# Bias loads of the first layer as one DMA per head with one semaphore per slot, the mask step on the vector queue regrouped, and small clean-ups (rneg, add_row, values)

A Trainium2 kernel in raw Bass, reviewed for correctness before it was run.

## The reference

~~~python
import numpy as np
import jax
import jax.numpy as jnp
def _softmax(x, axis=-1):
    return jax.nn.softmax(x, axis=axis)
def _gelu(x):
    return jax.nn.gelu(x, approximate=True)
def _silu(x):
    return jax.nn.silu(x)
def _sigmoid(x):
    return jax.nn.sigmoid(x)
def _layernorm(x, axis=-1, eps=1e-05):
    m = jnp.mean(x, axis=axis, keepdims=True)
    v = jnp.var(x, axis=axis, keepdims=True)
    return (x - m) / jnp.sqrt(v + eps)
def _scatter_add(tgt, idx, src, axis=0):
    return tgt.at[idx].add(src)
def _segment_sum(src, seg, n):
    return jax.ops.segment_sum(src, seg, n)
kernel_name = 'mk_cond_seq_d2_seqx_r4_638fbe'
def setup_inputs(seed: int=0):
    np.random.seed(seed)
    _w = jnp.asarray
    def _rec_inputs():
        import jax
        import jax.numpy as jnp
        _rk = jax.random.key(seed)
        x = -0.0005207 + 1.001 * jax.random.normal(jax.random.fold_in(_rk, 1), (4, 512, 256), jnp.float32)
        _lenS = 512 - jax.random.randint(jax.random.fold_in(_rk, 7), (4,), 0, max(1, 512 // 4) + 1, jnp.int32)
        _lenS2 = 512 - jax.random.randint(jax.random.fold_in(_rk, 8), (4,), 0, max(1, 512 // 4) + 1, jnp.int32)
        itok_B_34_63 = jax.random.randint(jax.random.fold_in(_rk, 12), (4,), 34, 64, jnp.int32)
        fside_Bx16xSxS_0 = -1.47943e-05 + 1.00017 * jax.random.normal(jax.random.fold_in(_rk, 13), (4, 16, 512, 512), jnp.float32)
        condB_gatescore = jax.random.uniform(jax.random.fold_in(_rk, 14), (4,), jnp.float32, 0.0, 0.581427)
        _validS = jnp.arange(512)[None, :] < _lenS[:, None]
        _validS2 = jnp.arange(512)[None, :] < _lenS2[:, None]
        _causal = jnp.tril(jnp.ones((512, 512), dtype=bool))
        mask_Bx1xSxS_bk0 = jnp.logical_not(jnp.broadcast_to(_validS[:, None, None, :], (4, 1, 512, 512)))
        return (x, itok_B_34_63, fside_Bx16xSxS_0, condB_gatescore, mask_Bx1xSxS_bk0)
    x, itok_B_34_63, fside_Bx16xSxS_0, condB_gatescore, mask_Bx1xSxS_bk0 = _rec_inputs()
    def _L0_cond_setup():
        import jax, jax.numpy as jnp
        import numpy as np
        import math
        D_MODEL = 256
        N_HEAD = 16
        HEAD_DIM = D_MODEL // N_HEAD
        D_FF = 1024
        NUM_STEPS = 100.0
        RESCALE = 4000.0
        EPS = 1e-05
        def _sin_emb(t):
            half = D_MODEL // 2
            x = t.astype(jnp.float32) / NUM_STEPS * RESCALE
            freqs = jnp.exp(jnp.arange(half, dtype=jnp.float32) * (-math.log(10000.0) / (half - 1)))
            e = x[:, None] * freqs[None, :]
            return jnp.concatenate([jnp.sin(e), jnp.cos(e)], axis=-1)
        def _ln(x):
            m = jnp.mean(x, axis=-1, keepdims=True)
            v = jnp.var(x, axis=-1, keepdims=True)
            return (x - m) / jnp.sqrt(v + EPS)
        def _gelu2(x):
            return x * jax.nn.sigmoid(1.702 * x)
        key = jax.random.key(seed)
        ks = jax.random.split(key, 24)
        B, S, D, F = (4, 128, D_MODEL, D_FF)
        std = 0.02
        inp = {'src': jax.random.normal(ks[0], (B, S, D), dtype=jnp.float32), 'src_mask': jax.random.randint(ks[1], (B, 1, S, S), 0, 2).astype(bool), 'timestep': jax.random.randint(ks[2], (B,), 0, 100, dtype=jnp.int32), 'attention_bias': jax.random.normal(ks[3], (B, N_HEAD, S, S), dtype=jnp.float32), 'W_ada': jax.random.normal(ks[4], (D, 2 * D), dtype=jnp.float32) * std, 'b_ada': jnp.zeros((2 * D,), dtype=jnp.float32), 'Wq': jax.random.normal(ks[5], (D, D), dtype=jnp.float32) * std, 'bq': jnp.zeros((D,), dtype=jnp.float32), 'Wk': jax.random.normal(ks[6], (D, D), dtype=jnp.float32) * std, 'bk': jnp.zeros((D,), dtype=jnp.float32), 'Wv': jax.random.normal(ks[7], (D, D), dtype=jnp.float32) * std, 'bv': jnp.zeros((D,), dtype=jnp.float32), 'Wo': jax.random.normal(ks[8], (D, D), dtype=jnp.float32) * std, 'bo': jnp.zeros((D,), dtype=jnp.float32), 'W1': jax.random.normal(ks[9], (D, F), dtype=jnp.float32) * std, 'b1': jnp.zeros((F,), dtype=jnp.float32), 'W2': jax.random.normal(ks[10], (F, D), dtype=jnp.float32) * std, 'b2': jnp.zeros((D,), dtype=jnp.float32), 'g2': jnp.ones((D,), dtype=jnp.float32), 'beta2': jnp.zeros((D,), dtype=jnp.float32)}
        return inp
    _L0_cond_all = _L0_cond_setup()
    _L0_cond_in = {k: v for k, v in _L0_cond_all.items() if k in ('W_ada', 'b_ada', 'Wq', 'bq', 'Wk', 'bk', 'Wv', 'bv', 'Wo', 'bo', 'W1', 'b1', 'W2', 'b2', 'g2', 'beta2')}
    del _L0_cond_all
    def _L1_cond_setup():
        import jax, jax.numpy as jnp
        import numpy as np
        D_MODEL = 256
        N_HEADS = 16
        D_HEAD = D_MODEL // N_HEADS
        D_FF = 1024
        EPS = 1e-05
        def layernorm(x, gamma, beta):
            mu = jnp.mean(x, axis=-1, keepdims=True)
            var = jnp.var(x, axis=-1, keepdims=True)
            return (x - mu) * jax.lax.rsqrt(var + EPS) * gamma + beta
        key = jax.random.key(seed)
        ks = jax.random.split(key, 16)
        B, T = (4, 512)
        s = 1.0 / np.sqrt(D_MODEL)
        sf = 1.0 / np.sqrt(D_FF)
        return {'x': jax.random.normal(ks[0], (B, T, D_MODEL), jnp.float32), 'gate_score': jax.random.uniform(ks[1], (B,), jnp.float32), 'Wq': jax.random.normal(ks[2], (D_MODEL, D_MODEL), jnp.float32) * s, 'bq': jnp.zeros((D_MODEL,), jnp.float32), 'Wk': jax.random.normal(ks[3], (D_MODEL, D_MODEL), jnp.float32) * s, 'bk': jnp.zeros((D_MODEL,), jnp.float32), 'Wv': jax.random.normal(ks[4], (D_MODEL, D_MODEL), jnp.float32) * s, 'bv': jnp.zeros((D_MODEL,), jnp.float32), 'Wo': jax.random.normal(ks[5], (D_MODEL, D_MODEL), jnp.float32) * s, 'bo': jnp.zeros((D_MODEL,), jnp.float32), 'W1': jax.random.normal(ks[6], (D_MODEL, D_FF), jnp.float32) * s, 'b1': jnp.zeros((D_FF,), jnp.float32), 'W2': jax.random.normal(ks[7], (D_FF, D_MODEL), jnp.float32) * sf, 'b2': jnp.zeros((D_MODEL,), jnp.float32), 'gamma1': jnp.ones((D_MODEL,), jnp.float32), 'beta1': jnp.zeros((D_MODEL,), jnp.float32), 'gamma2': jnp.ones((D_MODEL,), jnp.float32), 'beta2': jnp.zeros((D_MODEL,), jnp.float32)}
    _L1_cond_all = _L1_cond_setup()
    _L1_cond_in = {k: v for k, v in _L1_cond_all.items() if k in ('Wq', 'bq', 'Wk', 'bk', 'Wv', 'bv', 'Wo', 'bo', 'W1', 'b1', 'W2', 'b2', 'gamma1', 'beta1', 'gamma2', 'beta2')}
    del _L1_cond_all
    return {'x': x, 'itok_B_34_63': itok_B_34_63, 'fside_Bx16xSxS_0': fside_Bx16xSxS_0, 'condB_gatescore': condB_gatescore, 'mask_Bx1xSxS_bk0': mask_Bx1xSxS_bk0, 'L0_cond_W_ada': _L0_cond_in['W_ada'], 'L0_cond_b_ada': _L0_cond_in['b_ada'], 'L0_cond_Wq': _L0_cond_in['Wq'], 'L0_cond_bq': _L0_cond_in['bq'], 'L0_cond_Wk': _L0_cond_in['Wk'], 'L0_cond_bk': _L0_cond_in['bk'], 'L0_cond_Wv': _L0_cond_in['Wv'], 'L0_cond_bv': _L0_cond_in['bv'], 'L0_cond_Wo': _L0_cond_in['Wo'], 'L0_cond_bo': _L0_cond_in['bo'], 'L0_cond_W1': _L0_cond_in['W1'], 'L0_cond_b1': _L0_cond_in['b1'], 'L0_cond_W2': _L0_cond_in['W2'], 'L0_cond_b2': _L0_cond_in['b2'], 'L0_cond_g2': _L0_cond_in['g2'], 'L0_cond_beta2': _L0_cond_in['beta2'], 'L1_cond_Wq': _L1_cond_in['Wq'], 'L1_cond_bq': _L1_cond_in['bq'], 'L1_cond_Wk': _L1_cond_in['Wk'], 'L1_cond_bk': _L1_cond_in['bk'], 'L1_cond_Wv': _L1_cond_in['Wv'], 'L1_cond_bv': _L1_cond_in['bv'], 'L1_cond_Wo': _L1_cond_in['Wo'], 'L1_cond_bo': _L1_cond_in['bo'], 'L1_cond_W1': _L1_cond_in['W1'], 'L1_cond_b1': _L1_cond_in['b1'], 'L1_cond_W2': _L1_cond_in['W2'], 'L1_cond_b2': _L1_cond_in['b2'], 'L1_cond_gamma1': _L1_cond_in['gamma1'], 'L1_cond_beta1': _L1_cond_in['beta1'], 'L1_cond_gamma2': _L1_cond_in['gamma2'], 'L1_cond_beta2': _L1_cond_in['beta2']}
def reference(x, itok_B_34_63, fside_Bx16xSxS_0, condB_gatescore, mask_Bx1xSxS_bk0, L0_cond_W_ada, L0_cond_b_ada, L0_cond_Wq, L0_cond_bq, L0_cond_Wk, L0_cond_bk, L0_cond_Wv, L0_cond_bv, L0_cond_Wo, L0_cond_bo, L0_cond_W1, L0_cond_b1, L0_cond_W2, L0_cond_b2, L0_cond_g2, L0_cond_beta2, L1_cond_Wq, L1_cond_bq, L1_cond_Wk, L1_cond_bk, L1_cond_Wv, L1_cond_bv, L1_cond_Wo, L1_cond_bo, L1_cond_W1, L1_cond_b1, L1_cond_W2, L1_cond_b2, L1_cond_gamma1, L1_cond_beta1, L1_cond_gamma2, L1_cond_beta2):
    import jax
    import jax.numpy as jnp
    def _L0_cond_ref(src, src_mask, timestep, attention_bias, W_ada, b_ada, Wq, bq, Wk, bk, Wv, bv, Wo, bo, W1, b1, W2, b2, g2, beta2):
        import jax, jax.numpy as jnp
        import numpy as np
        import math
        D_MODEL = 256
        N_HEAD = 16
        HEAD_DIM = D_MODEL // N_HEAD
        D_FF = 1024
        NUM_STEPS = 100.0
        RESCALE = 4000.0
        EPS = 1e-05
        def _sin_emb(t):
            half = D_MODEL // 2
            x = t.astype(jnp.float32) / NUM_STEPS * RESCALE
            freqs = jnp.exp(jnp.arange(half, dtype=jnp.float32) * (-math.log(10000.0) / (half - 1)))
            e = x[:, None] * freqs[None, :]
            return jnp.concatenate([jnp.sin(e), jnp.cos(e)], axis=-1)
        def _ln(x):
            m = jnp.mean(x, axis=-1, keepdims=True)
            v = jnp.var(x, axis=-1, keepdims=True)
            return (x - m) / jnp.sqrt(v + EPS)
        def _gelu2(x):
            return x * jax.nn.sigmoid(1.702 * x)
        B, S, D = src.shape
        emb = jax.nn.silu(_sin_emb(timestep)) @ W_ada + b_ada
        scale, shift = jnp.split(emb[:, None, :], 2, axis=-1)
        x = _ln(src) * (1.0 + scale) + shift
        q = (x @ Wq + bq).reshape(B, S, N_HEAD, HEAD_DIM).transpose(0, 2, 1, 3)
        k = (x @ Wk + bk).reshape(B, S, N_HEAD, HEAD_DIM).transpose(0, 2, 1, 3)
        v = (x @ Wv + bv).reshape(B, S, N_HEAD, HEAD_DIM).transpose(0, 2, 1, 3)
        scores = jnp.einsum('bhqd,bhkd->bhqk', q / math.sqrt(HEAD_DIM), k)
        scores = scores + attention_bias
        scores = jnp.where(src_mask, -jnp.inf, scores.astype(jnp.float32))
        probs = jax.nn.softmax(scores, axis=-1).astype(v.dtype)
        ctx = jnp.einsum('bhqk,bhkd->bhqd', probs, v)
        ctx = ctx.transpose(0, 2, 1, 3).reshape(B, S, D)
        x = x + (ctx @ Wo + bo)
        h = _ln(x) * g2 + beta2
        ff = _gelu2(h @ W1 + b1) @ W2 + b2
        return x + ff
    def _L1_cond_ref(x, gate_score, Wq, bq, Wk, bk, Wv, bv, Wo, bo, W1, b1, W2, b2, gamma1, beta1, gamma2, beta2):
        import jax, jax.numpy as jnp
        import numpy as np
        D_MODEL = 256
        N_HEADS = 16
        D_HEAD = D_MODEL // N_HEADS
        D_FF = 1024
        EPS = 1e-05
        def layernorm(x, gamma, beta):
            mu = jnp.mean(x, axis=-1, keepdims=True)
            var = jnp.var(x, axis=-1, keepdims=True)
            return (x - mu) * jax.lax.rsqrt(var + EPS) * gamma + beta
        B, T, C = x.shape
        h = layernorm(x, gamma1, beta1)
        Q = (h @ Wq + bq).reshape(B, T, N_HEADS, D_HEAD).transpose(0, 2, 1, 3)
        K = (h @ Wk + bk).reshape(B, T, N_HEADS, D_HEAD).transpose(0, 2, 1, 3)
        V = (h @ Wv + bv).reshape(B, T, N_HEADS, D_HEAD).transpose(0, 2, 1, 3)
        scores = jnp.einsum('bhqd,bhkd->bhqk', Q, K) / np.sqrt(D_HEAD)
        causal = jnp.tril(jnp.ones((T, T), dtype=bool))
        scores = jnp.where(causal, scores, -jnp.inf)
        attn = jax.nn.softmax(scores, axis=-1)
        ctx = jnp.einsum('bhqk,bhkd->bhqd', attn, V)
        ctx = ctx.transpose(0, 2, 1, 3).reshape(B, T, C)
        attn_out = ctx @ Wo + bo
        x1 = x + attn_out
        h2 = layernorm(x1, gamma2, beta2)
        ff = jax.nn.gelu(h2 @ W1 + b1, approximate=False) @ W2 + b2
        x2 = x1 + ff
        g = gate_score[:, None, None]
        return x + g * (x2 - x)
    x = _L0_cond_ref(x, mask_Bx1xSxS_bk0, itok_B_34_63, fside_Bx16xSxS_0, L0_cond_W_ada, L0_cond_b_ada, L0_cond_Wq, L0_cond_bq, L0_cond_Wk, L0_cond_bk, L0_cond_Wv, L0_cond_bv, L0_cond_Wo, L0_cond_bo, L0_cond_W1, L0_cond_b1, L0_cond_W2, L0_cond_b2, L0_cond_g2, L0_cond_beta2)
    x = _L1_cond_ref(x, condB_gatescore, L1_cond_Wq, L1_cond_bq, L1_cond_Wk, L1_cond_bk, L1_cond_Wv, L1_cond_bv, L1_cond_Wo, L1_cond_bo, L1_cond_W1, L1_cond_b1, L1_cond_W2, L1_cond_b2, L1_cond_gamma1, L1_cond_beta1, L1_cond_gamma2, L1_cond_beta2)
    return x
_drawn_inputs = setup_inputs
def setup_inputs(seed=0):
    import zlib
    import numpy as np
    out = dict(_drawn_inputs(seed))
    spreads = {'L0_cond_b_ada': (0.0, 0.1),
     'L0_cond_bq': (0.0, 0.8),
     'L0_cond_bk': (0.0, 2.0),
     'L0_cond_bv': (0.0, 0.275),
     'L0_cond_bo': (0.0, 0.1),
     'L0_cond_b1': (0.0, 0.1),
     'L0_cond_b2': (0.0, 0.1),
     'L0_cond_g2': (1.0, 0.6),
     'L0_cond_beta2': (0.0, 0.768),
     'L1_cond_bq': (0.0, 0.8),
     'L1_cond_bk': (0.0, 2.0),
     'L1_cond_bv': (0.0, 0.355),
     'L1_cond_bo': (0.0, 0.383),
     'L1_cond_b1': (0.0, 0.648),
     'L1_cond_b2': (0.0, 0.462),
     'L1_cond_gamma1': (1.0, 0.6),
     'L1_cond_beta1': (0.0, 0.334),
     'L1_cond_gamma2': (1.0, 0.58),
     'L1_cond_beta2': (0.0, 0.63)}
    factors = {'fside_Bx16xSxS_0': 8.0, 'L0_cond_Wq': 8.0, 'L0_cond_Wk': 8.0, 'L0_cond_Wv': 3.067}
    for name, (base, spread) in spreads.items():
        noise = np.random.default_rng([zlib.crc32(name.encode()), seed]).standard_normal(out[name].shape)
        drawn = base * np.exp(spread * noise) if base else spread * noise
        out[name] = jnp.asarray(drawn.astype(out[name].dtype))
    for name, factor in factors.items():
        out[name] = (out[name] * factor).astype(out[name].dtype)
    return out
~~~

## The kernel before

This version passed the check below.

Parts that the change does not touch are left out, as marked.

~~~python
from contextlib import ExitStack
import numpy as np
import concourse.bass as bass
from concourse import mybir
F32 = mybir.dt.float32
BF16 = mybir.dt.bfloat16
U8 = mybir.dt.uint8
I32 = mybir.dt.int32
ALU = mybir.AluOpType
ACT = mybir.ActivationFunctionType
AX_X = mybir.AxisListType.X
P = 128
B, S, D = 4, 512, 256
H, DH, F = 16, 16, 1024
T = S // P
C = D // P
FC = F // P
G = 4
NG = H // G
QW = 32
PARTS = 3
Q_ROLE = [0, 0, 1, 0, 2, 1]
K_ROLE = [0, 1, 0, 2, 0, 1]
ROWS = DH * len(Q_ROLE)
SHIFT = ROWS + PARTS
QSCALE = DH ** -0.5
EPS = 1e-5
BIG = 1e37
GELU_K = 1.702
NUM_STEPS, RESCALE = 100.0, 4000.0
ROUND = 12582912.0
TWO_PI_HI, TWO_PI_MID = 6.28125, 0.0019350051879882812
TWO_PI_LO = float(2 * np.pi - TWO_PI_HI - TWO_PI_MID)
PI_IN = 3.1415925
ROLES_IN = 16 * 2 * len(Q_ROLE)
FREE = 4
T1, QK, VV, OO, T2, F1, F2 = 0, 2, 6, 10, 14, 16, 24
FILLS = 28
# ... lines 39 to 43 left out
LEAD = 2 * G + 2
TWO_SETS = H - LEAD + 1
MAX_STEPS = (3, 6)
SLOTS = [G, G + 2]
def pool_tiles(h):
    return T if h < G else T - 1
def masked_by_pool(h):
# ... lines 51 to 63 left out
DRAINS = [{e: sum(drainer(l, d) == e for d in range(FILLS)) for e in "av"} for l in range(2)]
M_USES = [[("raw", 0), ("raw", 1), ("channels", 0), ("raw", 2), ("raw", 3), ("channels", 1)],
          [("max", 0), ("max", 1), ("max", 2), ("max", 3), ("raw", 0), ("raw", 1), ("channels", 0), ("raw", 2),
           ("raw", 3), ("channels", 1)]]
V_STEPS = [25, 30]
def two_layers(nc, a, out):
# ... lines 70 to 72 left out
    part_dram = nc.dram_tensor("part_dram", (2, PARTS, D, S), BF16, kind="Internal").ap()
    max_dram = nc.dram_tensor("max_dram", (NG, PARTS * G * T, P), BF16, kind="Internal").ap()
    bias_dram = a["fside_Bx16xSxS_0"].rearrange("b h (t p) k -> (b h) p t k", p=P)
    x_dram = a["x"].rearrange("b (t p) d -> b p t d", p=P)
    out_dram = out.rearrange("b (t p) d -> b p t d", p=P)
# ... lines 78 to 82 left out
    with ExitStack() as ctx:
        def sb(name, shape, dt=F32):
            return ctx.enter_context(nc.sbuf_tensor(name, shape, dt))
        def ps(name, shape, dt=F32):
            return ctx.enter_context(nc.psum_tensor(name, shape, dt))
        def sem(name):
            return ctx.enter_context(nc.semaphore(name))
        def sem2(name):
            return [sem(f"{name}{l}") for l in range(2)]
        wq, wk, wv, wo = ([sb(f"{n}{l}", [P, C, D]) for l in range(2)] for n in ("wq", "wk", "wv", "wo"))
        w1 = [sb(f"w1_{l}", [P, C, F]) for l in range(2)]
# ... lines 94 to 112 left out
        mask_u8 = sb("mask_u8", [P, T, S], U8)
        mask_neg = sb("mask_neg", [P, T, S])
        mask_row = sb("mask_row", [P, 3, T])
        xin, xh, xr, resb, x1, xl1 = (sb(n, [P, T, D]) for n in ("xin", "xh", "xr", "resb", "x1", "xl1"))
        yout = resb
        stats = sb("stats", [P, T, 6])
        mv = sb("mv", [P, T, 2])
        var_eps, rstd, neg_half = (sb(n, [P, T]) for n in ("var_eps", "rstd", "neg_half"))
        hT = sb("hT", [P, C, S])
        q6 = sb("q6", [P, H, S], BF16)
        k6 = sb("k6", [P, H, S], BF16)
        vx = sb("vx", [P, T, H, QW])
        bias = sb("bias", [P, G, T, S])
        rmax = sb("rmax", [P, H, T])
        rneg = sb("rneg", [P, 2, 2, G * T])
        mparts = sb("mparts", [P, 2, PARTS, G * T], BF16)
        mT = sb("mT", [PARTS * G * T, 2, P], BF16)
        craw = hT
        ctxn = x1
        ctxd = xh[:, :, :].rearrange("p (c a) n -> p c (a n)", c=C)
        inv_sum = sb("inv_sum", [P, T, G])
        work = sb("work", [P, G * T * S])
        prob = work[:, :].rearrange("p (g n) -> p g n", g=G)
        prob1 = work[:, 0:SLOTS[1] * 1280].rearrange("p (s n) -> p s n", n=1280)
        qkf = work[:, 0:2048].rearrange("p (x c n) -> p x c n", x=2, c=C)
        rem = work[:, 2048:4096].rearrange("p (x c n) -> p x c n", x=2, c=C)
        part = work[:, 4096:7168].bitcast(BF16).rearrange("p (x w c n) -> p x w c n", x=2, w=PARTS, c=C)
# ... lines 140 to 146 left out
        psC = ps("psC", [P, S])
        psM = ps("psM", [P, S])
        s_banks = [[psS[:, 0, :], psS[:, 1, :]], [psS[:, 0, :], psS[:, 1, :], psT[:, 3, :]]]
        def turned_halves(h):
            if h >= TWO_SETS and (h - TWO_SETS) % 2 == 0:
                return psS[:, :, :].rearrange("p a n -> p (a n)"), psT[:, 3, :]
            return psT[:, 0:2, :].rearrange("p a n -> p (a n)"), psT[:, 2, :]
        weights_in, ada_w_in, consts_in = sem("weights_in"), sem("ada_w_in"), sem("consts_in")
        made = sem("made")
        embed, embed_act, ada_filled, ada_ready = (sem(n) for n in ("embed", "embed_act", "ada_filled", "ada_ready"))
        small_ready = sem("small_ready")
        x_in, mask_in, mask_ready, xin_used = sem("x_in"), sem("mask_in"), sem("mask_ready"), sem("xin_used")
        bias_in = [[sem(f"bias_in{s}_{half}") for half in range(2)] for s in range(G)]
        bias_masked, bias_masked_v, subbed_v, subbed_a = sem("bias_masked"), sem("bias_masked_v"), sem("subbed_v"), sem("subbed_a")
        v_step, measured = sem2("v_step"), sem2("measured")
        stats_ready, rstd_ready, norm_ready = sem2("stats_ready"), sem2("rstd_ready"), sem2("norm_ready")
        res_ready = sem2("res_ready")
        filled, drained_a, drained_v = sem2("filled"), sem2("drained_a"), sem2("drained_v")
        parts_ready, parts_out = sem2("parts_ready"), sem2("parts_out")
        roles_in = [[sem(f"roles_in{l}_{c}") for c in range(C)] for l in range(2)]
        s_filled, s_drained = sem2("s_filled"), sem2("s_drained")
        t_filled, exped = sem2("t_filled"), sem2("exped")
        pv_done = sem2("pv_done")
        raw_ready, raw_turned, ctx_normed = sem2("raw_ready"), sem2("raw_turned"), sem2("ctx_normed")
        ctx_turned, ctx_ready = sem2("ctx_turned"), sem2("ctx_ready")
        mparts_ready, m_filled, m_drained = sem("mparts_ready"), sem("m_filled"), sem("m_drained")
        m_out = sem("m_out")
        m_rows = [sem(f"m_rows{g}") for g in range(2)]
        sig_ready = sem("sig_ready")
        y_ready, y_out = sem("y_ready"), sem("y_out")
        N_W, N_C, N_MADE, N_EMBED, N_SMALL = 16 * 12, 16 * 19, 9, 15, 5 + B
        def wait_drained(eng, l, b, d):
# ... lines 179 to 183 left out
        class Target:
            def __init__(self, eng, sem, first, step):
                self.eng, self.sem, self.step = eng, sem, step
                self.reg = eng.alloc_register()
                eng.reg_mov(self.reg, first)
            def wait(self, value):
                if isinstance(value, int):
                    self.eng.wait_ge(self.sem, value)
                else:
                    self.eng.wait_ge(self.sem, self.reg)
                    self.eng.reg_add(self.reg, self.reg, self.step)
        block = ctx.enter_context(nc.Block())
        @block.sync
        def _(sp):
            def col(v, n):
                return v.rearrange("(c p) -> p c", p=P)[:, 0:n]
            def row_all(v, n):
                return v.rearrange("(a n) -> a n", a=1).to_broadcast([P, n])
            def load_first():
                sp.dma_start(xin[:, :, :], x_dram[0]).then_inc(x_in, 16)
                sp.dma_start(mask_u8[:, :, :], mask_dram[0]).then_inc(mask_in, 16)
            def load_bias(b, h):
                for half in range(2):
                    tiles = slice(half * T // 2, (half + 1) * T // 2)
                    sp.dma_start(bias[:, h % G, tiles, :], bias_dram[b * H + h][:, tiles, :]).then_inc(bias_in[h % G][half], 16)
            load_first()
            sp.dma_start(wada, par[0]["W_ada"].rearrange("(c p) n -> p c n", p=P)).then_inc(ada_w_in, 16)
            sp.dma_start(bada, row_all(par[0]["b_ada"], 2 * D)).then_inc(ada_w_in, 16)
            sp.dma_start(step_i[:, :], a["itok_B_34_63"].rearrange("(a n) -> a n", a=1).to_broadcast([P, B])).then_inc(ada_w_in, 16)
            sp.dma_start(freq[:, :], freq_dram).then_inc(ada_w_in, 16)
            sp.dma_start(gate[:, :, 0], row_all(a["condB_gatescore"], B)).then_inc(consts_in, 16)
            n = 16
            for l in range(2):
                loads = [(bqk[l][:, 0, :], col(par[l]["bq"], C)), (bqk[l][:, 1, :], col(par[l]["bk"], C)),
                         (b1[l][:, :], col(par[l]["b1"], FC)), (gb2[l][:, 0, :], col(gam[l], C)),
                         (gb2[l][:, 1, :], col(bet[l], C)), (bv_all[l][:, :], row_all(par[l]["bv"], D)),
                         (bo_all[l][:, :], row_all(par[l]["bo"], D)), (b2_all[l][:, :], row_all(par[l]["b2"], D))]
                if l:
                    loads += [(gb1[:, 0, :], col(par[1]["gamma1"], C)), (gb1[:, 1, :], col(par[1]["beta1"], C))]
                for dst, src in loads:
                    with nc.allow_non_contiguous_dma(reason="per-channel columns, once"):
                        sp.dma_start(dst, src).then_inc(consts_in, 16)
                    n += 16
            assert n == N_C
            for h in range(2):
                load_bias(0, h)
            n = 0
            for l in range(2):
                for dst, name in ((wq, "Wq"), (wk, "Wk"), (wv, "Wv"), (wo, "Wo"), (w1, "W1"), (w2, "W2")):
                    sp.dma_start(dst[l][:, :, :], par[l][name].rearrange("(c p) n -> p c n", p=P)).then_inc(weights_in, 16)
                    n += 16
            assert n == N_W
            for h in range(2, G):
                load_bias(0, h)
            def to_roles(l, b):
                for c in range(C):
                    if l:
                        sp.wait_ge(roles_in[0][c], FREE + (b + 1) * ROLES_IN)
                        sp.wait_ge(pv_done[0], FREE + (b + 1) * NG * T)
                    else:
                        sp.wait_ge(roles_in[1][c], FREE + b * ROLES_IN)
                        sp.wait_ge(pv_done[1], FREE + b * NG * T)
                    sp.wait_ge(parts_ready[l], b * C + c + 1)
                    for x in range(2):
                        sp.dma_start(part_dram[x].rearrange("w (c p) n -> c p w n", p=P)[c], part[:, x, :, c, :]).then_inc(parts_out[l], 16)
                    sp.wait_ge(parts_out[l], b * 32 * C + 32 * (c + 1))
                    for x, (dst, roles) in enumerate(((q6, Q_ROLE), (k6, K_ROLE))):
                        for r, w in enumerate(roles):
                            sp.dma_start(dst[r * DH:(r + 1) * DH, c * H // C:(c + 1) * H // C, :],
                                         part_dram[x, w, c * P:(c + 1) * P].rearrange("(h d) n -> d h n", d=DH)).then_inc(roles_in[l][c], 16)
            def max_rows(b, g):
                sp.wait_ge(m_drained, FREE + b * NG + g + 1)
                sp.dma_start(max_dram[g], mT[:, g % 2, :]).then_inc(m_out, 16)
                sp.wait_ge(m_out, b * 16 * NG + 16 * (g + 1))
                sp.dma_start(q6[ROWS:SHIFT, g * G:(g + 1) * G, :].rearrange("p h (t k) -> p (h t) k", k=P),
                             max_dram[g].rearrange("(w r) k -> w r k", w=PARTS)).then_inc(m_rows[g % 2], 16)
            def load_rows(b):
                sp.dma_start(xin[:, :, :], x_dram[b]).then_inc(x_in, 16)
                sp.dma_start(mask_u8[:, :, :], mask_dram[b]).then_inc(mask_in, 16)
            def reload(b, h):
                sp.wait_ge(t_filled[0], FREE + b * 2 * H + 2 * (h - G) + 2)
                load_bias(b, h)
            def batch(b, more):
                for h in range(G + 1, H):
                    reload(b, h)
                if more:
                    sp.wait_ge(mask_ready, FREE + b + 1)
                    load_rows(b + 1)
                to_roles(1, b)
                for g in range(NG):
                    max_rows(b, g)
                if more:
                    for h in range(G):
                        sp.wait_ge(t_filled[0], FREE + b * 2 * H + 2 * (H - G + h) + 2)
                        load_bias(b + 1, h)
                if more:
                    to_roles(0, b + 1)
# ... lines 281 to 290 left out
        def _(pool):
            from_free = [xin_used, mask_ready, m_drained, m_filled, y_out, bias_masked, *t_filled, *roles_in[0], *roles_in[1], *pv_done,
                         *drained_v, *s_drained, *raw_ready, *ctx_normed, *ctx_ready]
            for i, s in enumerate(from_free):
                pool.memset(free[:, i:i + 1], 0.0).then_inc(s, FREE)
            pool.memset(ident[:, :], 0.0).then_inc(made, 1)
            pool.memset(ident_b[:, :], 0.0).then_inc(made, 1)
            pool.memset(later_key[:, :], 0.0).then_inc(made, 1)
            pool.memset(later_key_t[:, :], 0.0).then_inc(made, 1)
            pool.memset(neg_half[:, :], -0.5).then_inc(made, 1)
            pool.wait_ge(made, 5)
            for m in (ident, ident_b):
                pool.affine_select(out=m[:, :], in_=m[:, :], compare_op=ALU.not_equal, fill=1.0, base=0,
                                   pattern=[[-1, P]], channel_multiplier=1).then_inc(made, 1)
            pool.affine_select(out=later_key[:, :], in_=later_key[:, :], compare_op=ALU.is_ge, fill=-BIG, base=0,
                               pattern=[[-1, P]], channel_multiplier=1).then_inc(made, 1)
            pool.affine_select(out=later_key_t[:, :], in_=later_key_t[:, :], compare_op=ALU.is_ge, fill=-BIG, base=0,
                               pattern=[[1, P]], channel_multiplier=-1).then_inc(made, 1)
            def inv_std(l, b, which):
                for t in range(T):
                    pool.wait_ge(stats_ready[l], b * 2 * T + which * T + t + 1)
                    pool.tensor_tensor(rstd[:, t:t + 1], var_eps[:, t:t + 1], neg_half[:, t:t + 1], ALU.pow).then_inc(rstd_ready[l], 1)
            def add_row(dst, src, row, ready, was=None):
                for t in range(T):
                    pool.tensor_tensor(dst[:, t, :], src[:, t, :], row[:, :], ALU.add).then_inc(ready, 1)
            def add_masks(b, heads):
                for h in heads:
                    if h == 0:
                        pool.wait_ge(mask_ready, FREE + b + 1)
                    for t in range(pool_tiles(h)):
                        if t % (T // 2) == 0:
                            pool.wait_ge(bias_in[h % G][2 * t // T], b * 16 * NG + 16 * (h // G + 1))
                        pool.tensor_tensor(bias[:, h % G, t, :], bias[:, h % G, t, :], mask_neg[:, t, :], ALU.add).then_inc(bias_masked, 1)
            def start_batch(b):
                inv_std(0, b, 0)
                add_masks(b, range(G))
            def batch(b, more):
                for l in range(2):
                    if l:
                        inv_std(1, b, 0)
                    if l == 0:
                        add_masks(b, range(G, H))
                    if l:
                        pool.wait_ge(drained_v[0], FREE + (b + 1) * DRAINS[0]["v"])
                    else:
                        pool.wait_ge(norm_ready[0], b * 2 * T + T)
                        pool.wait_ge(y_out, FREE + b * 16)
                    add_row(resb, xl1 if l else xr, bo_all[l], res_ready[l])
                    if l and more:
                        start_batch(b + 1)
                    inv_std(l, b, 1)
                    per = 8 + 4 * l
                    add_row(resb, x1, b2_all[l], res_ready[l])
                    if l:
                        for t in range(T):
                            pool.wait_ge(res_ready[1], b * per + 5 + t)
                            pool.tensor_tensor(resb[:, t, :], resb[:, t, :], xl1[:, t, :], ALU.subtract).then_inc(res_ready[1], 1)
            pool.wait_ge(consts_in, N_C)
            start_batch(0)
            with pool.Fori(0, B - 1) as b:
                batch(b, True)
            batch(B - 1, False)
        @block.scalar
        def _(act):
# ... lines 355 to 358 left out
            def out_of_bank(l, b, d, dst, scale, shift):
                act.wait_ge(filled[l], b * FILLS + d + 1)
                act.activation(dst, psT[:, d % 4, :], ACT.Identity, scale=scale, bias=shift).then_inc(drained_a[l], 1)
            def from_max(b, h, t):
                act.wait_ge(s_drained[0], FREE + b * H * T + h * T + t + 1)
                act.activation(bias[:, h % G, t, :], bias[:, h % G, t, :], ACT.Identity, scale=-1.0,
                               bias=rmax[:, h, t:t + 1]).then_inc(subbed_a, 1)
            def keep_context(l, b, g):
                act.wait_ge(pv_done[l], FREE + b * NG * T + T * (g + 1))
                if g >= 2:
                    act.wait_ge(raw_turned[l], b * NG + g - 1)
                act.activation(craw[:, g % 2, :], psC[:, :], ACT.Copy).then_inc(raw_ready[l], 1)
            def keep_channels(l, b, c):
                act.wait_ge(ctx_turned[l], b * C + c + 1)
                act.activation(ctxd[:, c, :], psM[:, :], ACT.Copy).then_inc(ctx_ready[l], 1)
            def exps(l, b, h, halves=(0, 1)):
                for p in halves:
# ... lines 376 to 379 left out
                    if l:
                        lo, n = (0, 896) if p == 0 else (896, 384)
                        src, dst = turned_halves(h)[p][:, 0:n], prob1[:, h % SLOTS[1], lo:lo + n]
                    else:
                        src, dst = psT[:, 2 * p:2 * p + 2, :].rearrange("p a n -> p (a n)"), prob[:, h % G, p * 1024:(p + 1) * 1024]
                    act.activation(dst, src, ACT.Exp, scale=1.0 if l else -1.0).then_inc(exped[l], 1)
            def max_out(b, g):
                act.wait_ge(m_filled, FREE + b * NG + g + 1)
# ... lines 388 to 400 left out
            def batch(b, more):
                for l in range(2):
# ... lines 403 to 445 left out
                    for f in range(FC):
                        d = F1 + f
                        act.wait_ge(filled[l], b * FILLS + d + 1)
                        if l:
                            act.activation(gT[:, f, :], psT[:, d % 4, :], ACT.Gelu, bias=b1[1][:, f:f + 1]).then_inc(drained_a[1], 1)
                        else:
                            if f >= 2:
                                wait_drained(act, 0, b, d - 2)
                            act.activation(sig[:, f % 2, :], psT[:, d % 4, :], ACT.Sigmoid, scale=GELU_K,
                                           bias=b1k[:, f:f + 1]).then_inc(sig_ready, 1)
                if more:
                    for h in range(G):
# ... lines 458 to 469 left out
        def _(pe):
# ... lines 471 to 481 left out
            def bank(l, b, d, more=False):
# ... lines 483 to 492 left out
                return psT[:, d % 4, :]
            def transposed(l, b, d, src, which, between=False):
                dst = [bank(l, b, d + c, between) for c in range(C)]
                for t in range(T):
# ... lines 497 to 501 left out
            def scores(l, b, h, t):
                i = h * T + t
                banks = s_banks[l]
                if i >= len(banks):
                    pe.wait_ge(s_drained[l], FREE + b * H * T + i - len(banks) + 1)
                elif l:
                    pe.wait_ge(s_drained[0], FREE + (b + 1) * H * T)
                else:
# ... lines 510 to 516 left out
            def half_free(l, b, h, p):
                if l and h == TWO_SETS:
                    pe.wait_ge(s_drained[1], FREE + (b + 1) * H * T)
                elif l and h > TWO_SETS:
                    pe.wait_ge(exped[l], b * 2 * H + 2 * (h - 2) + p + 1)
                elif h >= 1:
                    pe.wait_ge(exped[l], b * 2 * H + 2 * h + p - 1)
            def turn(b, h, kt):
# ... lines 525 to 532 left out
                for t in range(T):
                    mm = pe.transpose(psT[:, kt, t * P:(t + 1) * P], bias[:, h % G, t, kt * P:(kt + 1) * P], ident[:, :])
                if kt % 2:
                    mm.then_inc(t_filled[0], 1)
            def turned_scores(b, h, tiles):
                for kt in tiles:
                    n = S - kt * P
                    if kt % 2 == 0:
# ... lines 541 to 547 left out
            def bank_m_free(l, b, use):
# ... lines 549 to 551 left out
                if kind == "max":
                    pe.wait_ge(m_drained, FREE + b * NG + n + 1)
                elif kind == "raw":
                    pe.wait_ge(ctx_normed[l], FREE + b * NG + n + 1)
                else:
                    pe.wait_ge(ctx_ready[l], FREE + b * C + n + 1)
            def turn_context(l, b, g):
                bank_m_free(l, b, M_USES[l].index(("raw", g)))
                pe.wait_ge(raw_ready[l], FREE + b * NG + g + 1)
                for t in range(T):
                    mm = pe.transpose(psM[:, t * P:(t + 1) * P], craw[:, g % 2, t * P:(t + 1) * P], ident[:, :])
                mm.then_inc(raw_turned[l], 1)
            def turn_channels(l, b, c):
                bank_m_free(l, b, M_USES[l].index(("channels", c)))
                pe.wait_ge(ctx_normed[l], FREE + b * NG + 2 * c + 2)
                for t in range(T):
                    mm = pe.transpose(psM[:, t * P:(t + 1) * P], ctxn[:, t, c * P:(c + 1) * P], ident[:, :])
                mm.then_inc(ctx_turned[l], 1)
            def turn_max(b, g):
                bank_m_free(1, b, M_USES[1].index(("max", g)))
                mparts_target.wait(b * NG + g + 1)
                pe.transpose(psM[:, :].bitcast(BF16)[0:PARTS * G * T, 0:P], mparts[:, g % 2, :, :].rearrange("p w r -> p (w r)"), ident_b[:, :])\
                    .then_inc(m_filled, 1)
            def values(l, b, g, key_tiles=range(T)):
                if key_tiles[0]:
                    pass
                elif g:
                    pe.wait_ge(raw_ready[l], FREE + b * NG + g)
                elif l:
                    pe.wait_ge(raw_ready[0], FREE + (b + 1) * NG)
                else:
                    pe.wait_ge(raw_ready[1], FREE + b * NG)
                at = [0, 512, 896, 1152]
                for kt in key_tiles:
                    if kt % 2 == 0:
                        pe.wait_ge(exped[l], b * 2 * H + 2 * G * (g + 1) - 1 + kt // 2)
                    for j in range(G):
                        lo = kt * P if l else 0
                        rhs = prob1[:, (g * G + j) % SLOTS[1], at[kt]:at[kt] + S - lo] if l else prob[:, j, kt * S:(kt + 1) * S]
                        mm = pe.matmul(psC[j * QW:(j + 1) * QW, lo:S], vx[:, kt, g * G + j, :], rhs,
                                       start=kt == 0, stop=kt == T - 1)
                    mm.then_inc(pv_done[l], 1)
            def project_qk(l, b, chunks=range(C)):
                for n in chunks:
# ... lines 596 to 615 left out
            def batch(b, more):
                for l in range(2):
# ... lines 618 to 641 left out
                    else:
# ... lines 643 to 650 left out
                        for h in range(H):
                            if h % G == 0:
                                pe.wait_ge(m_rows[h // G % 2], b * 32 + 16 * (h // G // 2 + 1))
                            for t, tiles in enumerate(((0,), (1,), (2, 3), ())):
                                turned_scores(b, h, tiles)
                                if LEAD + h < H:
# ... lines 657 to 712 left out
        def _(dve):
# ... lines 714 to 745 left out
            for l in range(2):
                dve.tensor_scalar(bqk[l][:, 0, :], bqk[l][:, 0, :], QSCALE, None, ALU.mult).then_inc(small_ready, 1)
            dve.tensor_scalar(b1k[:, :], b1[0][:, :], GELU_K, None, ALU.mult).then_inc(small_ready, 1)
            dve.memset(k6[ROWS:SHIFT, :, :], 1.0).then_inc(small_ready, 1)
            dve.memset(vx[:, :, :, :], 1.0).then_inc(small_ready, 1)
            for b in range(B):
                dve.wait_ge(ada_filled, b + 1)
                slot = (b - 1) % B
                dve.tensor_tensor(ada[:, slot, :], psS[:, b % 2, :], bada, ALU.add).then_inc(ada_ready, 1)
                dve.wait_ge(ada_ready, b + 2)
                dve.tensor_scalar(ada[:, slot, 0:D], ada[:, slot, 0:D], 1.0, None, ALU.add).then_inc(small_ready, 1)
            dve.wait_ge(small_ready, N_SMALL)
            measured_target = [Target(dve, measured[l], first, 1) for l, first in enumerate((T + 1, 1))]
# ... lines 759 to 767 left out
            def add_residual(l, b, d, dst, t):
                dve.wait_ge(filled[l], b * FILLS + d + 1)
                dve.tensor_tensor(dst, psT[:, d % 4, 0:D], resb[:, t, :], ALU.add).then_inc(drained_v[l], 1)
            def normalise(l, b, which, slot=0, keep_next=False):
                src = x1 if which else xl1 if l else xin
# ... lines 773 to 780 left out
                for i in range(T + 3):
# ... lines 782 to 784 left out
                    if t < T:
# ... lines 786 to 788 left out
                        elif l:
                            add_residual(0, b, F2 + t, xl1[:, t, :], t)
                            own_drained(0, b, F2 + t)
                        dve.bn_stats(stats[:, t, :], src[:, t, :]).then_inc(measured[l], 1)
                    t = i - 1
                    if 0 <= t < T:
                        measured_target[l].wait(base + t + 1)
                        step(l, dve.bn_aggr(mv[:, t, :], stats[:, t, :]))
                        stepped(l, b)
                        dve.tensor_scalar(var_eps[:, t:t + 1], mv[:, t, 1:2], EPS, None, ALU.add).then_inc(stats_ready[l], 1)
                    t = i - 2
                    if 0 <= t < T:
# ... lines 801 to 809 left out
                        else:
                            dve.tensor_scalar(xh[:, t, :], src[:, t, :], mv[:, t, 0:1], rstd[:, t:t + 1], ALU.subtract, ALU.mult)\
                                .then_inc(norm_ready[l], 1)
                    t = i - 2
                    if adaptive and 0 <= t < T:
# ... lines 815 to 818 left out
                        dve.scalar_tensor_tensor(out=xr[:, t, :], in0=xr[:, t, :], scalar=rstd[:, t:t + 1], in1=ada[:, slot, D:2 * D],
                                                 op0=ALU.mult, op1=ALU.add).then_inc(norm_ready[0], 1)
            def turn_mask(b):
                low, inf, nan = (mask_row[:, i, :] for i in range(3))
                dve.wait_ge(mask_in, b * 16 + 16)
                dve.wait_ge(bias_masked, FREE + b * masked_by_pool(H))
                step(0, dve.tensor_scalar(mask_neg[:, :, :], mask_u8[:, :, :], -BIG, None, ALU.mult))
                stepped(0, b)
                step(0, dve.tensor_reduce(low, mask_neg[:, :, :], AX_X, ALU.max))
                stepped(0, b)
                step(0, dve.tensor_scalar(inf, low, 1e30, None, ALU.mult))
                stepped(0, b)
                step(0, dve.tensor_tensor(nan, inf, inf, ALU.subtract))
                stepped(0, b)
                for t in range(T):
                    last = dve.tensor_scalar(mask_neg[:, t, :], mask_neg[:, t, :], nan[:, t:t + 1], None, ALU.add)
                last.then_inc(mask_ready, 1)
            def split(l, b, c):
                dve.wait_ge(drained_a[l], b * DRAINS[l]["a"] + drains(l, QK + 2 * c + 1))
                full, left = qkf[:, :, c, :], rem[:, :, c, :]
                high, middle, low = (part[:, :, w, c, :] for w in range(PARTS))
                step(l, dve.tensor_copy(high, full))
                stepped(l, b)
                step(l, dve.tensor_tensor(left, full, high, ALU.subtract))
                stepped(l, b)
                step(l, dve.tensor_copy(middle, left))
                stepped(l, b)
                dve.tensor_tensor(low, left, middle, ALU.subtract).then_inc(parts_ready[l], 1)
            def keep_values(l, b, t):
                dve.wait_ge(filled[l], b * FILLS + VV + t + 1)
                dve.tensor_tensor(vx[:, t, :, 0:DH], psT[:, (VV + t) % 4, 0:D].rearrange("p (h d) -> p h d", d=DH),
                                  bv_all[l][:, :].rearrange("p (h d) -> p h d", d=DH), ALU.add).then_inc(drained_v[l], 1)
            def add_bias(b, h, t):
                i = h * T + t
                scores_target.wait(b * H * T + i + 1)
                dve.tensor_tensor_reduce(bias[:, h % G, t, :], s_banks[0][i % 2], bias[:, h % G, t, :], 1.0, -3e38,
                                         ALU.add, ALU.max, rmax[:, h, t:t + 1]).then_inc(s_drained[0], 1)
            def from_max(b, h, t):
                i = h * T + t
                dve.wait_ge(s_drained[0], FREE + b * H * T + i + 1)
                dve.tensor_scalar(bias[:, h % G, t, :], bias[:, h % G, t, :], rmax[:, h, t:t + 1], -1.0, ALU.subtract, ALU.mult)\
                    .then_inc(subbed_v, 1)
            def head_scores(b, h):
                for t in range(T):
                    if t == 1 and pool_tiles(h) < T:
                        dve.wait_ge(bias_in[h % G][1], b * 16 * NG + 16 * (h // G + 1))
                        dve.tensor_tensor(bias[:, h % G, T - 1, :], bias[:, h % G, T - 1, :], mask_neg[:, T - 1, :], ALU.add)\
                            .then_inc(bias_masked_v, 1)
                    if t >= pool_tiles(h):
                        dve.wait_ge(bias_masked_v, b * (H - G) + h - G + 1)
                    elif h >= G:
                        dve.wait_ge(bias_masked, FREE + b * masked_by_pool(H) + masked_by_pool(h) + t + 1)
                    elif t == 0:
                        dve.wait_ge(bias_masked, FREE + b * masked_by_pool(H) + masked_by_pool(h + 1))
                    add_bias(b, h, t)
                    if t and t - 1 not in act_tiles(h):
                        from_max(b, h, t - 1)
            def find_max(b, h, t):
                i = h * T + t
                dve.wait_ge(s_filled[1], b * H * T + i + 1)
                dve.tensor_reduce(rmax[:, h, t:t + 1], s_banks[1][i % 3][:, 0:width(t)], AX_X, ALU.max).then_inc(s_drained[1], 1)
            def split_max(b, g):
                m = rmax[:, g * G:(g + 1) * G, :].rearrange("p h t -> p (h t)")
                high, middle, low = (mparts[:, g % 2, w, :] for w in range(PARTS))
                left = rneg[:, g % 2, 0, :]
                dve.wait_ge(s_drained[1], FREE + b * H * T + G * T * (g + 1))
                dve.wait_ge(m_filled, FREE + b * NG + max(g - 1, 0))
                step(1, dve.tensor_scalar(high, m, -1.0, None, ALU.mult))
                stepped(1, b)
                step(1, dve.scalar_tensor_tensor(out=left, in0=m, scalar=-1.0, in1=high, op0=ALU.mult, op1=ALU.subtract))
                stepped(1, b)
                step(1, dve.tensor_copy(middle, left))
                stepped(1, b)
                dve.tensor_tensor(low, left, middle, ALU.subtract).then_inc(mparts_ready, 1)
            def divide_by_sums(l, b, g):
                rows = psM[:, :].rearrange("p (t j e) -> p t j e", t=T, e=QW)
                dve.wait_ge(raw_turned[l], b * NG + g + 1)
# ... lines 896 to 904 left out
            def batch(b, more):
                steps[1] = 0
                for l in range(2):
# ... lines 908 to 937 left out
                    if l == 0:
                        for f in range(FC):
                            dve.wait_ge(sig_ready, b * FC + f + 1)
                            dve.scalar_tensor_tensor(out=gT[:, f, :], in0=psT[:, (F1 + f) % 4, :], scalar=b1[0][:, f:f + 1],
                                                     in1=sig[:, f % 2, :], op0=ALU.add, op1=ALU.mult).then_inc(drained_v[0], 1)
                dve.wait_ge(res_ready[1], (b + 1) * 12)
                for t in range(T):
# ... lines 945 to 947 left out
                for t in range(T):
                    own_drained(1, b, F2 + t)
                    dve.scalar_tensor_tensor(out=yout[:, t, :], in0=yout[:, t, :], scalar=gate[:, b, :], in1=xl1[:, t, :],
                                             op0=ALU.mult, op1=ALU.add).then_inc(y_ready, 1)
            start_rows(0, B - 1)
            turn_mask(0)
# ... lines 954 to 963 left out
_NAMES = ("x itok_B_34_63 fside_Bx16xSxS_0 condB_gatescore mask_Bx1xSxS_bk0 "
# ... lines 965 to 968 left out
def kernel(**inputs):
# ... lines 970 to 975 left out
    for name in _NAMES:
        v = _np.ascontiguousarray(inputs[name])
        arrays[f"in_{name}"] = v
        args[name] = nc.dram_tensor(f"in_{name}", v.shape, _mybir.dt.from_np(v.dtype), kind="ExternalInput").ap()
    out = nc.dram_tensor("out", (B, S, D), F32, kind="ExternalOutput").ap()
# ... lines 981 to 984 left out
~~~

## The change

The first layer's attention bias was loaded into each of four SBUF slots as two half-head DMAs with a semaphore per half. This version loads a whole head with one DMA and one semaphore per slot, so Pool waits once per head and the vector engine masks its share of tiles at the head's start. It also drops an unused half of `rneg`, drops an unused argument of `add_row`, and writes the guard in `values` as a plain condition. The arithmetic is meant to stay the same.

~~~diff
--- before.py
+++ after.py
@@ -123,9 +123,9 @@
         k6 = sb("k6", [P, H, S], BF16)
         vx = sb("vx", [P, T, H, QW])
         bias = sb("bias", [P, G, T, S])
         rmax = sb("rmax", [P, H, T])
-        rneg = sb("rneg", [P, 2, 2, G * T])
+        rneg = sb("rneg", [P, 2, G * T])
         mparts = sb("mparts", [P, 2, PARTS, G * T], BF16)
         mT = sb("mT", [PARTS * G * T, 2, P], BF16)
         craw = hT
         ctxn = x1
@@ -155,9 +155,9 @@
         made = sem("made")
         embed, embed_act, ada_filled, ada_ready = (sem(n) for n in ("embed", "embed_act", "ada_filled", "ada_ready"))
         small_ready = sem("small_ready")
         x_in, mask_in, mask_ready, xin_used = sem("x_in"), sem("mask_in"), sem("mask_ready"), sem("xin_used")
-        bias_in = [[sem(f"bias_in{s}_{half}") for half in range(2)] for s in range(G)]
+        bias_in = [sem(f"bias_in{s}") for s in range(G)]
         bias_masked, bias_masked_v, subbed_v, subbed_a = sem("bias_masked"), sem("bias_masked_v"), sem("subbed_v"), sem("subbed_a")
         v_step, measured = sem2("v_step"), sem2("measured")
         stats_ready, rstd_ready, norm_ready = sem2("stats_ready"), sem2("rstd_ready"), sem2("norm_ready")
         res_ready = sem2("res_ready")
@@ -201,12 +201,8 @@
                 return v.rearrange("(a n) -> a n", a=1).to_broadcast([P, n])
             def load_first():
                 sp.dma_start(xin[:, :, :], x_dram[0]).then_inc(x_in, 16)
                 sp.dma_start(mask_u8[:, :, :], mask_dram[0]).then_inc(mask_in, 16)
-            def load_bias(b, h):
-                for half in range(2):
-                    tiles = slice(half * T // 2, (half + 1) * T // 2)
-                    sp.dma_start(bias[:, h % G, tiles, :], bias_dram[b * H + h][:, tiles, :]).then_inc(bias_in[h % G][half], 16)
             load_first()
             sp.dma_start(wada, par[0]["W_ada"].rearrange("(c p) n -> p c n", p=P)).then_inc(ada_w_in, 16)
             sp.dma_start(bada, row_all(par[0]["b_ada"], 2 * D)).then_inc(ada_w_in, 16)
             sp.dma_start(step_i[:, :], a["itok_B_34_63"].rearrange("(a n) -> a n", a=1).to_broadcast([P, B])).then_inc(ada_w_in, 16)
@@ -225,17 +221,17 @@
                         sp.dma_start(dst, src).then_inc(consts_in, 16)
                     n += 16
             assert n == N_C
             for h in range(2):
-                load_bias(0, h)
+                sp.dma_start(bias[:, h, :, :], bias_dram[h]).then_inc(bias_in[h], 16)
             n = 0
             for l in range(2):
                 for dst, name in ((wq, "Wq"), (wk, "Wk"), (wv, "Wv"), (wo, "Wo"), (w1, "W1"), (w2, "W2")):
                     sp.dma_start(dst[l][:, :, :], par[l][name].rearrange("(c p) n -> p c n", p=P)).then_inc(weights_in, 16)
                     n += 16
             assert n == N_W
             for h in range(2, G):
-                load_bias(0, h)
+                sp.dma_start(bias[:, h, :, :], bias_dram[h]).then_inc(bias_in[h], 16)
             def to_roles(l, b):
                 for c in range(C):
                     if l:
                         sp.wait_ge(roles_in[0][c], FREE + (b + 1) * ROLES_IN)
@@ -256,8 +252,10 @@
                 sp.dma_start(max_dram[g], mT[:, g % 2, :]).then_inc(m_out, 16)
                 sp.wait_ge(m_out, b * 16 * NG + 16 * (g + 1))
                 sp.dma_start(q6[ROWS:SHIFT, g * G:(g + 1) * G, :].rearrange("p h (t k) -> p (h t) k", k=P),
                              max_dram[g].rearrange("(w r) k -> w r k", w=PARTS)).then_inc(m_rows[g % 2], 16)
+            def load_bias(b, h):
+                sp.dma_start(bias[:, h % G, :, :], bias_dram[b * H + h]).then_inc(bias_in[h % G], 16)
             def load_rows(b):
                 sp.dma_start(xin[:, :, :], x_dram[b]).then_inc(x_in, 16)
                 sp.dma_start(mask_u8[:, :, :], mask_dram[b]).then_inc(mask_in, 16)
             def reload(b, h):
@@ -309,18 +307,17 @@
             def inv_std(l, b, which):
                 for t in range(T):
                     pool.wait_ge(stats_ready[l], b * 2 * T + which * T + t + 1)
                     pool.tensor_tensor(rstd[:, t:t + 1], var_eps[:, t:t + 1], neg_half[:, t:t + 1], ALU.pow).then_inc(rstd_ready[l], 1)
-            def add_row(dst, src, row, ready, was=None):
+            def add_row(dst, src, row, ready):
                 for t in range(T):
                     pool.tensor_tensor(dst[:, t, :], src[:, t, :], row[:, :], ALU.add).then_inc(ready, 1)
             def add_masks(b, heads):
                 for h in heads:
                     if h == 0:
                         pool.wait_ge(mask_ready, FREE + b + 1)
+                    pool.wait_ge(bias_in[h % G], b * 16 * NG + 16 * (h // G + 1))
                     for t in range(pool_tiles(h)):
-                        if t % (T // 2) == 0:
-                            pool.wait_ge(bias_in[h % G][2 * t // T], b * 16 * NG + 16 * (h // G + 1))
                         pool.tensor_tensor(bias[:, h % G, t, :], bias[:, h % G, t, :], mask_neg[:, t, :], ALU.add).then_inc(bias_masked, 1)
             def start_batch(b):
                 inv_std(0, b, 0)
                 add_masks(b, range(G))
@@ -572,16 +569,15 @@
                 mparts_target.wait(b * NG + g + 1)
                 pe.transpose(psM[:, :].bitcast(BF16)[0:PARTS * G * T, 0:P], mparts[:, g % 2, :, :].rearrange("p w r -> p (w r)"), ident_b[:, :])\
                     .then_inc(m_filled, 1)
             def values(l, b, g, key_tiles=range(T)):
-                if key_tiles[0]:
-                    pass
-                elif g:
-                    pe.wait_ge(raw_ready[l], FREE + b * NG + g)
-                elif l:
-                    pe.wait_ge(raw_ready[0], FREE + (b + 1) * NG)
-                else:
-                    pe.wait_ge(raw_ready[1], FREE + b * NG)
+                if key_tiles[0] == 0:
+                    if g:
+                        pe.wait_ge(raw_ready[l], FREE + b * NG + g)
+                    elif l:
+                        pe.wait_ge(raw_ready[0], FREE + (b + 1) * NG)
+                    else:
+                        pe.wait_ge(raw_ready[1], FREE + b * NG)
                 at = [0, 512, 896, 1152]
                 for kt in key_tiles:
                     if kt % 2 == 0:
                         pe.wait_ge(exped[l], b * 2 * H + 2 * G * (g + 1) - 1 + kt // 2)
@@ -858,13 +854,12 @@
                 dve.wait_ge(s_drained[0], FREE + b * H * T + i + 1)
                 dve.tensor_scalar(bias[:, h % G, t, :], bias[:, h % G, t, :], rmax[:, h, t:t + 1], -1.0, ALU.subtract, ALU.mult)\
                     .then_inc(subbed_v, 1)
             def head_scores(b, h):
-                for t in range(T):
-                    if t == 1 and pool_tiles(h) < T:
-                        dve.wait_ge(bias_in[h % G][1], b * 16 * NG + 16 * (h // G + 1))
-                        dve.tensor_tensor(bias[:, h % G, T - 1, :], bias[:, h % G, T - 1, :], mask_neg[:, T - 1, :], ALU.add)\
-                            .then_inc(bias_masked_v, 1)
+                for t in range(pool_tiles(h), T):
+                    dve.wait_ge(bias_in[h % G], b * 16 * NG + 16 * (h // G + 1))
+                    dve.tensor_tensor(bias[:, h % G, t, :], bias[:, h % G, t, :], mask_neg[:, t, :], ALU.add).then_inc(bias_masked_v, 1)
+                for t in range(T):
                     if t >= pool_tiles(h):
                         dve.wait_ge(bias_masked_v, b * (H - G) + h - G + 1)
                     elif h >= G:
                         dve.wait_ge(bias_masked, FREE + b * masked_by_pool(H) + masked_by_pool(h) + t + 1)
@@ -879,9 +874,9 @@
                 dve.tensor_reduce(rmax[:, h, t:t + 1], s_banks[1][i % 3][:, 0:width(t)], AX_X, ALU.max).then_inc(s_drained[1], 1)
             def split_max(b, g):
                 m = rmax[:, g * G:(g + 1) * G, :].rearrange("p h t -> p (h t)")
                 high, middle, low = (mparts[:, g % 2, w, :] for w in range(PARTS))
-                left = rneg[:, g % 2, 0, :]
+                left = rneg[:, g % 2, :]
                 dve.wait_ge(s_drained[1], FREE + b * H * T + G * T * (g + 1))
                 dve.wait_ge(m_filled, FREE + b * NG + max(g - 1, 0))
                 step(1, dve.tensor_scalar(high, m, -1.0, None, ALU.mult))
                 stepped(1, b)
~~~

## The check

The check is the build for the chip, then a run in the instruction-level simulator with its race detector on. The run must end, and the outputs must be finite and agree with the reference within bounds. The ways it can end:

A. it passes
B. a data race: two accesses to the same memory (SBUF, PSUM or DRAM) that nothing orders, a PSUM bank conflict among them
C. a semaphore race: a wait that different increments can meet, or an increment or clear that is not ordered with a wait and can change what the wait sees
D. deadlock or hang: instructions wait on each other for ever, whether the build finds the cycle, the simulator stops, or the run times out
E. NaN or inf turns up in an output or on the way
F. wrong values: finite, but they differ from the reference by more than the check allows
G. a read of memory that was never written or still holds another tile's data, or an access out of bounds
H. the build refuses the kernel: no space, an operand or instruction that the hardware rules do not allow, or a check of the builder such as low-precision accumulation
I. the chip stops the program with an error

## The review, before the run

**Counts on `bias_in`.** Slot s receives heads s, s+4, s+8 and s+12 in each batch, so NG = 4 DMAs of 16, or 64 per batch. Both waiters use `b * 16 * NG + 16 * (h // G + 1)`. For head 6 of batch 1 that is 64 + 32 = 96, and six loads of slot 2 give 96. The first loads, `bias_dram[h]` into slot h, give 16 against a wait of 16.

**One semaphore with one DMA in flight.** By the Trainium skill's page on DMA, only the full increment shows that all data landed, and two DMAs in flight on one semaphore spoil that. Here the next load of a slot follows `sp.wait_ge(t_filled[0], FREE + b * 2 * H + 2 * (h - G) + 2)`, or its batch-crossing twin. The second `t_filled` increment of a head comes after its last transposes. Those consume tiles that went through Pool's mask or the DVE's mask, then `add_bias`, then `from_max`. Both waits on the old value therefore precede the next increment.

**Overwriting a slot.** The single DMA covers all four tiles, after both halves of the old head have been transposed. The two half DMAs were issued back to back under the same wait, so this ordering is unchanged.

**Deadlock from the moved mask step (least trusted place).** For h >= 4, `head_scores` now waits on `bias_in[h % G]` before `add_bias(b, h, 0)`. Previously tile 0 was drained before the wait on the second half.
- Tile 0 already needed `bias_masked` from Pool, which needed the first half of that head's load.
- Both half loads had the same prerequisite, `t_filled` of head h-4, and SP had no wait between them.
- The new wait therefore adds no producer that tile 0 did not already need. Any cycle through the PE, ACT or SP order would have hung the earlier version.
- For h < 4, `pool_tiles(h)` is T, so the new loop is empty.

**Hazards in the moved step.** Pool writes tiles 0..2 and the DVE writes tile 3, so they are disjoint.
- The DMA's write of tile 3 is ordered by the wait on `bias_in`.
- The DVE then reads tile 3 in `add_bias` after `bias_masked_v` reaches `b * (H - G) + h - G + 1`. There is one increment per head from 4 to 15, so 12 per batch, and the counts match. This is the same-engine wait that the skill's VectorE page asks for.
- `mask_neg` is written by the DVE in `turn_mask`. Heads 0..3 have waited for Pool's `bias_masked`, which follows `mask_ready`, so the write is complete before head 4 reads it.
- The rewrite of `mask_neg` for the next batch comes after the last head's wait on `bias_masked_v`, and `turn_mask` waits for Pool's reads.

**Pool.** One wait before tiles 0..2 or 0..3 covers all that the two waits it replaces covered. `bias_masked` still rises once per tile, so `masked_by_pool` still holds.

**Shapes.** `bias[:, h, :, :]` and `bias_dram[h]` are both [128, 4, 512] with 2 KiB runs, a pattern like the `xin` load. Each DMA has 512 runs, far from any descriptor limit. `load_bias` is now defined before `reload`, and the early loads no longer call it.

**`rneg`.** It is now [P, 2, 16], and `left = rneg[:, g % 2, :]` has the same [P, 16] shape as `m` and `high`. Index 1 of the removed axis has no visible user. Later tensors move down by 128 bytes, which keeps element alignment and frees space.

**`values`.** `if key_tiles[0] == 0:` with the three nested branches issues the same waits as before. `add_row` is never called with `was` in the Pool code, which is shown in full.

**Numerics.** The same operations run on the same operands, and only the place of one add in the DVE queue moved.

**Left open.** Omitted lines could still index `bias_in[s][half]` or the old `rneg` axis, which would fail at build. The visible users are all converted.

Chances: A 93%, B 1.5%, C 1%, D 2%, E 0.3%, F 0.7%, G 0.5%, H 0.8%, I 0.2%.

Forecast: A

## The result

The version passed the check.

## Why

The version passed. No earlier try and no run with a part left out is printed, so the reasons below come from the printed code and from the fact that the version before also passed.

**One semaphore per slot.** Each slot gets one DMA of 16 per head and `NG` = 4 heads per batch, or 64 per batch. Pool and the vector engine both wait for `b * 16 * NG + 16 * (h // G + 1)`. Head 4 of batch 0 is the second load of slot 0, so the wait is 32 and the count is 32. Head 13 of batch 1 uses slot 1. It waits for 64 + 64 = 128, and eight loads give 128.

The slip to fear is merging the semaphores but not the DMAs. Each head would then add 32, and a wait for 16 could be met by a mix of engine completions from both halves.

**Reuse of a slot while in flight.** `reload` first runs `sp.wait_ge(t_filled[0], FREE + b * 2 * H + 2 * (h - G) + 2)`. For head 5 of batch 0 this is FREE + 4, the count after both halves of heads 0 and 1. The slot's old occupant, head 1, has then been turned in full.

The single DMA rewrites all four tiles, so the second `t_filled` is essential. Waiting for FREE + 3 would let it overwrite tiles whose later key columns the tensor engine had still to read. The load that crosses into the next batch uses the same form with `2 * (H - G + h) + 2`.

**The moved mask step.** In `head_scores` the vector queue now waits on `bias_in[h % G]` and masks tile 3 before `add_bias` of tile 0. In the earlier order, tile 0 came first and the wait on the second half came at `t == 1`.

For tile 0 of heads 4 to 15 the only new need is that the second half of the same load has landed. Tile 0 of these heads already waits for Pool's `bias_masked`. Pool reaches that only after its own `bias_in` wait, and both half DMAs were issued by one SP call behind one `t_filled` wait. A cycle through the new wait would also have stopped the earlier version at tile 0.

**Tile 3 on the vector engine.** Pool writes tiles 0 to 2 and the vector engine writes tile 3, so they are disjoint. `add_bias` reads tile 3 after `bias_masked_v` reaches `b * (H - G) + h - G + 1`. Heads 4 to 15 each give one increment, so 12 per batch, equal to `H - G`. With that wait the read does not rest on queue order alone.

`mask_neg` is ready because Pool waits for `mask_ready` at head 0, and the vector engine waits for Pool's masking of heads 0 to 3 before head 4.

**The clean-ups.** `left = rneg[:, g % 2, :]` keeps the shape [P, 16]. The new condition in `values` issues the same waits in the same cases. `add_row` loses an argument that no printed call passes.

**Not settled.** The pass does not show the cost of having Pool wait for a whole head instead of half of one, and no timing is printed. The waits inside `turn` and the load of head 4 stand in lines left out. The pass agrees with them being right but does not display them.

## On a chip

By the Trainium skill's page on VectorE, a same-engine read after write is not made safe by queue order on the chip, so the kept `bias_masked_v` wait is the ordering to rely on there as well. The stale reads measured on that page were between consecutive instructions, and here other vector instructions stand between the mask add and the read of tile 3. By its SBUF page, a vector instruction with two SBUF inputs, such as the moved mask add, can block a Pool instruction that reads SBUF, which affects time and not values. A run on a chip was not shown.

## The review in hindsight

The forecast was right. The step that decided it was comparing the prerequisites of the moved wait with those of tile 0. Tile 0 already needed Pool's `bias_masked`, Pool needed the same head's load, and both half loads stood behind one `t_filled` wait with no SP wait between them. That closed the place where the change moves a wait ahead of other work on the vector queue. Pool's wait for the second half also moves, from tile 2 to the head's start, and it rests on the same load.

The counts for `bias_in` and `bias_masked_v` were worked with numbers, and the reuse of a slot was tied to the second `t_filled` increment.

One argument is thinner than it reads. The review states that the transposes consume tiles which went through the mask, `add_bias` and `from_max`. The waits in `turn` that enforce this are in lines left out, so the firmer support is that the change leaves those waits alone and the earlier version passed.

## What to carry to other kernels

When two DMAs become one, recount the semaphore over every trip, check both waiters against the new step, and check that the wait before the DMA covers the whole region it now overwrites. When a wait moves earlier in an engine's queue, list what its producer needs. Check whether the instruction it now precedes already needed all of that, the producer's place in its own queue included; whatever it did not need is where to look for a cycle. Keep the completion wait between a write and a read on the same vector engine when regrouping such code.
